# A change to a kernel

A Trainium2 kernel in raw Bass. Each change is traced through the code before it is run; then its result is given, and at the end why.

## The inputs

From the reference program:

~~~python
kernel_name = 'mk_xattn_ffn_d1_seqx_r8_af38a8'
~~~

The reference program's inputs, by name, type and shape:

~~~text
x: float32 [16, 256, 128]
ctx_1024: float32 [16, 1601, 128]
L0_xattn_q_w: float32 [128, 128]
L0_xattn_q_b: float32 [128]
L0_xattn_k_w: float32 [128, 128]
L0_xattn_k_b: float32 [128]
L0_xattn_v_w: float32 [128, 128]
L0_xattn_v_b: float32 [128]
L0_xattn_o_w: float32 [128, 128]
L0_xattn_o_b: float32 [128]
L0_ffn_router_w: float32 [8, 128]
L0_ffn_w1: float32 [8, 128, 512]
L0_ffn_w2: float32 [8, 512, 128]
~~~

## The kernel

This version passes the check below. Parts that the changes do not touch are left out, as marked.

~~~python
from contextlib import ExitStack
import numpy as np
import concourse.bass as bass
from concourse import mybir
F32 = mybir.dt.float32
F32R = mybir.dt.float32r
BF16 = mybir.dt.bfloat16
I32 = mybir.dt.int32
U32 = mybir.dt.uint32
ALU = mybir.AluOpType
ACT = mybir.ActivationFunctionType
AX = mybir.AxisListType.X
P = 128
BATCHES = 16
TOKENS = 256
CONTEXT = 1601
DIM = 128
HEADS = 16
HD = DIM // HEADS
BLOCK = 64
TILES = TOKENS // P
GROUPS = HEADS // 4
UNITS = GROUPS * TILES
EXPERTS = 8
HIDDEN = 512
ALL = BATCHES * TOKENS
CAPACITY = int(1.25 * ALL * 2 / EXPERTS) + 1
QUEUE = 1344
INIT_P = 64
INIT_R = QUEUE // INIT_P
USED = 1284
ROW = DIM + 2
EPS = 1e-5
MASKED = -1e30
FAR = float(1 << 20)
PARTS = 3
PAIRS = 6
FLAG_ROW = PAIRS * HD
MAX_ROWS = FLAG_ROW + 1
CONST_ROWS = P - FLAG_ROW
MASK_ROW = 64
KEY_TILE = [0, 0, 1, 2]
BIAS_ROWS = 96
CHUNKS = [512, 512, USED - 1024]
FC = HIDDEN // P
IDENT, COSQ, SINQ, COSK, SINK = 0, P, P + TOKENS, P + 2 * TOKENS, P + 3 * TOKENS
EXPERT = P + 4 * TOKENS
LIMIT = EXPERT + 8
START = LIMIT + 8
TOK = START + 8
CONSTS = TOK + 2
WQ, WQR, WK, WKR, WV, WO, WR = (n * DIM for n in range(7))
WEIGHTS = WR + EXPERTS
def build(nc, x, ctx_in, weights, col_bias, row_bias, consts, consts16, q_rows, k_rows, w1, w2, out):
    scr_q = nc.dram_tensor("q_scratch", [2, MASK_ROW, HEADS * TOKENS], BF16).ap()
    scr_k = nc.dram_tensor("k_scratch", [2, FLAG_ROW, HEADS * TOKENS], BF16).ap()
    queues = nc.dram_tensor("queues", [EXPERTS * QUEUE + 4 * TOKENS, ROW], F32).ap()
    es = ExitStack()
    with es:
        def sb(name, shape, dt=F32):
            return es.enter_context(nc.sbuf_tensor(name, shape, dt))
        def two(name, shape, dt=F32):
            return [sb(f"{name}{n}", shape, dt) for n in range(2)]
        def sem(name):
            return es.enter_context(nc.semaphore(name))
        bank = [es.enter_context(nc.psum_tensor(f"bank{n}", [P, 512], F32)) for n in range(8)]
        cst = sb("cst", [P, CONSTS])
        cst16 = sb("cst16", [P, 3 * P], BF16)
        wts = sb("wts", [P, WEIGHTS])
        cbias = sb("cbias", [P, 5])
        rbias = sb("rbias", [P, DIM])
        rbias16 = sb("rbias16", [P, 2, DIM], BF16)
        rbias_rest = sb("rbias_rest", [P, 2, DIM])
        bias_rows = sb("bias_rows", [BIAS_ROWS, TILES, DIM], BF16)
        ident = cst[:, IDENT:IDENT + P]
        ident16, earlier16, ones16 = (cst16[:, n * P:(n + 1) * P] for n in range(3))
        count = sb("count", [P, EXPERTS])
        tag_step = sb("tag_step", [P, 2, TILES])
        half_neg = sb("half_neg", [P, TILES])
        nowhere = two("nowhere", [P, 2 * TILES])
        sums = sb("sums", [P, 2 * TILES])
        xin = two("xin", [P, TILES, DIM])
        cin = two("cin", [P, TILES, DIM])
        xn1 = two("xn1", [P, TILES, DIM])
        stats1 = sb("stats1", [P, TILES, 6])
        mv1 = sb("mv1", [P, TILES, 2])
        var1 = sb("var1", [P, TILES])
        rstd1 = sb("rstd1", [P, TILES])
        xcT = two("xcT", [P, 2 * TOKENS])
        straight = sb("straight", [P, 2, TOKENS])
        turned = sb("turned", [P, 2, TOKENS])
        qk = sb("qk", [P, 2, TOKENS])
        rest = sb("rest", [P, 2, TOKENS])
        parts = sb("parts", [P, PARTS, 2, TOKENS], BF16)
        v_sb = two("v_sb", [P, 3, HEADS, 32])
        maxima = two("maxima", [P, HEADS, TILES])
        max_parts = two("max_parts", [P, 2, 8, TILES], BF16)
        maxT = two("maxT", [2 * 8 * TILES, P], BF16)
        probs = two("probs", [P, 512])
        csb = two("csb", [P, GROUPS, TOKENS])
        recip = two("recip", [P, HEADS])
        ctxn = sb("ctxn", [P, TILES, DIM])
        ctxT = sb("ctxT", [P, TOKENS])
# ... lines 104 to 123 left out
        empty = sb("empty", [INIT_P, INIT_R, ROW])
        xs = two("xs", [P, 11, ROW])
        row_gate = two("row_gate", [P, 11])
        row_token = two("row_token", [P, 11], I32)
# ... lines 128 to 131 left out
        share = sb("share", [P, 11])
        total = two("total", [P, 11])
        w1raw = two("w1raw", [P, HIDDEN])
        w2raw = two("w2raw", [P, FC, DIM])
        w1p = two("w1p", [P, 2, HIDDEN], F32R)
        w2p = two("w2p", [P, 2, FC, DIM], F32R)
        xTp = two("xTp", [P, 2, 512], F32R)
        yT = two("yT", [P, 512])
        ys = two("ys", [P, 4, DIM])
        with ExitStack() as packs:
            def pack_buffers(name, shape):
                return [packs.enter_context(nc.sbuf_tensor(f"{name}{n}", shape, BF16)) for n in range(2)]
            q_pack = pack_buffers("q_pack", [P, HEADS, TOKENS])
            k_pack = pack_buffers("k_pack", [P, 2, HEADS, TOKENS])
        hid = two("hid", [P, FC, 512])
        hidp = two("hidp", [P, 2, FC, 512], F32R)
        S = {}
        for name in """consts_in masks_in pack_rows_in masks_made vbias_mm obias_s x_in c_in bias_s bias_made init_made spare_made init_out dump_out v_ones counted half_set
            stats1_s mv1_s var1_s rstd1_s xn1_s xt_mm xct_s q_mm k_mm roped_q roped_k qk_s part1 rest_s part2 part3
            scr_w packed0 packed1 packed2 packed3 a_mm max_s mparts mt_mm mt_s m_packed0 m_packed1 v_mm v_s b_mm prob_s pv_mm csb_s
            ct_mm rec_s norm_s ctxt_mm ctxt_s y_mm xr_in x1_s stats2_s mv2_s var2_s rstd2_s xn2_s
            tags_set rowcopy_s base_s tok_s base_out0 base_out1 xn2t_mm xn2t_s logit_mm top_s exp_gate gate_s both_s prefix_mm ranked
            router indexed xs_cleared past_dve past_pool past_sp scattered0 scattered1
            xs_in vacant_s tags_s w_in w_hi w_lo xt2_mm xt_hi xt_lo up_mm silu_s h_hi h_lo down_mm yt_s yt_mm ys_s added0 added1 added2""".split():
            S[name] = sem(name)
        block = es.enter_context(nc.Block())
        def after(eng, name, per, batch, n=None):
            n = per if n is None else n
            if isinstance(batch, int):
                if batch >= BATCHES:
                    batch, n = BATCHES - 1, per
                if batch * per + n <= 0:
                    return
            eng.wait_ge(S[name], batch * per + n)
        def after_same(eng, name, per, par, pair, ahead):
            n = pair + (par + ahead) // 2
            if not isinstance(n, int) or n >= 0:
                eng.wait_ge(S[f"{name}{(par + ahead) % 2}"], n * per + per)
        CONST_LOADS = 5 * 16
        PACK_ROWS = 6 * 16
        ROUTER = 8
        def apart(eng, name):
            eng.sem_inc(S[name], 1)
        def on(batch):
            return not isinstance(batch, int) or 0 <= batch < BATCHES
        FIRST, LOOP, END, LAST = -4, 2, 10, 18
        def steps(eng, body):
            for k in range(FIRST, LOOP):
                body(k, k % 2, k // 2)
            with eng.Fori(0, (END - LOOP) // 2) as n:
                body(n * 2 + LOOP, 0, n + LOOP // 2)
                body(n * 2 + (LOOP + 1), 1, n + LOOP // 2)
            for k in range(END, LAST):
                body(k, k % 2, k // 2)
        EX_LOOP, EX_END = 1, 7
        def experts(eng, body):
            body(0, 0)
            with eng.Fori(0, (EX_END - EX_LOOP) // 2) as n:
                body(n * 2 + EX_LOOP, 1)
                body(n * 2 + (EX_LOOP + 1), 0)
            body(7, 1)
        NCH = len(CHUNKS)
        def chunk_done(eng, name, per, e, c, n=None):
            n = per if n is None else n
            v = (e * NCH + c) * per + n
            if isinstance(e, int) and v <= 0:
                return
            eng.wait_ge(S[name], v)
        def added_all(eng, e):
            for c in range(NCH):
                eng.wait_ge(S[f"added{c}"], e * (16 * len(tiles_of(c))))
        def tiles_of(c):
            return [(4 * c + t, t * P, min(P, CHUNKS[c] - t * P)) for t in range(-(-CHUNKS[c] // P))]
        @block.sync
        def _(sp):
            def load_x(j, par):
                if not on(j):
                    return
                after(sp, "xn1_s", 2, j - 2)
                apart(sp, "past_sp")
                after(sp, "stats1_s", 2, j - 1)
                apart(sp, "past_sp")
                sp.dma_start(xin[par][:], x[j, :, :].rearrange("(t p) c -> p t c", p=P)).then_inc(S["x_in"], 16)
            def load_context(j, par):
                if not on(j):
                    return
                after(sp, "xt_mm", 1, j - 1)
                apart(sp, "past_sp")
                sp.dma_start(cin[par][:], ctx_in[j, 0:TOKENS, :].rearrange("(t p) c -> p t c", p=P)).then_inc(S["c_in"], 16)
            load_x(0, 0)
            load_context(0, 0)
            sp.dma_start(cst[:], consts).then_inc(S["consts_in"], 16)
            sp.dma_start(wts[:], weights).then_inc(S["consts_in"], 16)
            sp.dma_start(cbias[:], col_bias).then_inc(S["consts_in"], 16)
            sp.dma_start(rbias[:], row_bias.unsqueeze(0).to_broadcast([P, DIM])).then_inc(S["consts_in"], 16)
# ... lines 227 to 230 left out
            for n in range(2):
# ... lines 232 to 234 left out
                for v in range(2):
                    sp.dma_start(k_pack[n][FLAG_ROW:MASK_ROW, v, :, :],
                                 k_rows[0:MASK_ROW - FLAG_ROW, v, :].unsqueeze(1).to_broadcast(
                                     [MASK_ROW - FLAG_ROW, HEADS, TOKENS])).then_inc(S["pack_rows_in"], 16)
            def empty_queues(first, last):
                for e in range(first, last):
                    sp.dma_start(queues[e * QUEUE:(e + 1) * QUEUE, :].rearrange("(p r) c -> p r c", p=INIT_P),
                                 empty[:]).then_inc(S["init_out"], 16)
            load_context(1, 1)
# ... lines 244 to 247 left out
            REST_OF_QUEUES = [(2, 4), (4, 6), (6, 7), (7, 8)]
            def parts_out(j, par, s):
# ... lines 250 to 252 left out
                if s == 0:
# ... lines 254 to 258 left out
                    for part, at, times in ((0, 0, 3), (1, 3, 2), (2, 5, 1)):
                        sp.dma_start(to[:, at:at + times, :],
                                     parts[:, part, 0, :].unsqueeze(1).to_broadcast([P, times, TOKENS])
                                     ).then_inc(S["scr_w"], 16)
                else:
                    for at, run in ((0, 3), (3, 2), (5, 1)):
                        sp.dma_start(to[:, at:at + run, :], parts[:, 0:run, 1, :]).then_inc(S["scr_w"], 16)
# ... lines 266 to 280 left out
            def maxima(j, par, half):
                if not on(j):
                    return
                after(sp, "mt_s", 2, j, half + 1)
                apart(sp, "past_sp")
                sp.dma_start(q_pack[par][MAX_ROWS:MAX_ROWS + 2, 8 * half:8 * half + 8, :].rearrange("p h t -> p (h t)"),
                             maxT[half][:]).then_inc(S[f"m_packed{half}"], 16)
            def body(k, par, pair):
                other = 1 - par
                if isinstance(k, int) and k == -2:
                    sp.wait_ge(S["pack_rows_in"], PACK_ROWS)
                pack(k + 1, other, 3)
# ... lines 293 to 295 left out
                pack(k + 2, par, 0)
                if not (isinstance(k, int) and k == FIRST):
                    if not (isinstance(k, int) and k == FIRST + 1):
                        load_context(k + 4, par)
                    load_x(k + 5, other)
                maxima(k + 1, other, 0)
                pack(k + 2, par, 1)
                if on(k - 2):
                    after(sp, "base_s", 1, k - 2)
                    sp.dma_start(out[bass.ds((k - 2) * TOKENS, TOKENS), :].rearrange("(t p) c -> p t c", p=P),
                                 base[par][:]).then_inc(S[f"base_out{par}"], 16)
                if on(k):
                    after(sp, "x1_s", 1, k - 2)
                    apart(sp, "past_sp")
                    after(sp, "xr_in", 16, k - 1)
                    apart(sp, "past_sp")
                    sp.dma_start(xres[par][:], x[k, :, :].rearrange("(t p) c -> p t c", p=P)).then_inc(S["xr_in"], 16)
                pack(k + 2, par, 2)
                if isinstance(k, int) and -2 <= k < LOOP:
                    empty_queues(*REST_OF_QUEUES[k + 2])
            steps(sp, body)
            def load_expert(e, par):
                if isinstance(e, int) and e >= EXPERTS:
                    return
                if not isinstance(e, int) or e >= 2:
                    sp.wait_ge(S["tags_s"], (e - 1) * 2)
                    apart(sp, "past_sp")
                chunk_done(sp, "xt2_mm", 1, e - 1, 0)
                apart(sp, "past_sp")
                start = e * QUEUE
                sp.dma_start(xs[par][:, 0:10, :],
                             queues[bass.ds(start, 10 * P), :].rearrange("(p t) c -> p t c", t=10)).then_inc(S["xs_in"], 16)
                sp.dma_start(xs[par][0:USED - 10 * P, 10, :],
                             queues[bass.ds(start + 10 * P, USED - 10 * P), :]).then_inc(S["xs_in"], 16)
            def load_weights(e, par):
                if isinstance(e, int) and e >= EXPERTS:
                    return
                if not isinstance(e, int) or e >= 2:
                    sp.wait_ge(S["w_lo"], (e - 1) * 2)
                    apart(sp, "past_sp")
                if not isinstance(e, int) or e >= 1:
                    sp.wait_ge(S["w_hi"], e * 2)
                    apart(sp, "past_sp")
                sp.dma_start(w1raw[par][:], w1[e, :, :]).then_inc(S["w_in"], 16)
                sp.dma_start(w2raw[par][:], w2[e, :, :].rearrange("(c f) h -> f c h", f=P)).then_inc(S["w_in"], 16)
            load_weights(0, 0)
            sp.wait_ge(S["xs_cleared"], 2)
            for n in range(2):
                sp.wait_ge(S[f"scattered{n}"], BATCHES // 2 * 2 * TILES * 16)
            load_expert(0, 0)
            def body2(e, par):
                load_weights(e + 1, 1 - par)
                load_expert(e + 1, 1 - par)
            experts(sp, body2)
            sp.wait_ge(S["init_out"], 16 * EXPERTS)
            sp.wait_ge(S["dump_out"], 16)
            for n in range(2):
                sp.wait_ge(S[f"base_out{n}"], 16 * BATCHES // 2)
            added_all(sp, EXPERTS)
        @block.tensor
        def _(pe):
            def mm(o, l, r, start=True, stop=True):
                return nc.tensor.matmul(o, l, r, start=start, stop=stop)
            ab, bb, cb = bank[0:2], bank[2:4], bank[4]
            m0, m1, m2 = bank[5:8]
            def readers(k, *waits):
                for name, per, batch, n in (waits if isinstance(k, int) else waits[-1:]):
                    after(pe, name, per, batch, n)
            def in_turn(n, this, before):
                return before[n:] + this[:n]
            def m0_read(k, n):
                readers(k, *in_turn(n, [("v_s", 1, k + 1, 1), ("norm_s", 2, k - 1, 1), ("roped_q", 2, k + 3, 2),
                                        ("ranked", 1, k - 2, 1)],
                                    [("v_s", 1, k, 1), ("norm_s", 2, k - 2, 1), ("roped_q", 2, k + 2, 2),
                                     ("ranked", 1, k - 3, 1)]))
            def m1_read(k, n):
                readers(k, *in_turn(n, [("mt_s", 2, k, 2), ("xct_s", 1, k + 3, 1), ("norm_s", 2, k - 1, 2),
                                        ("mt_s", 2, k + 1, 1), ("ctxt_s", 1, k - 1, 1)],
                                    [("mt_s", 2, k - 1, 2), ("xct_s", 1, k + 2, 1), ("norm_s", 2, k - 2, 2),
                                     ("mt_s", 2, k, 1), ("ctxt_s", 1, k - 2, 1)]))
            def m2_read(k, n):
                readers(k, *in_turn(n, [("xn2t_s", 1, k - 2, 1), ("indexed", 2, k - 2, 2), ("roped_k", 2, k + 3, 2),
                                        ("x1_s", 1, k - 1, 1)],
                                    [("xn2t_s", 1, k - 3, 1), ("indexed", 2, k - 3, 2), ("roped_k", 2, k + 2, 2),
                                     ("x1_s", 1, k - 2, 1)]))
            def scores_by_query(j, par, u):
# ... lines 382 to 387 left out
                for hj in range(4):
                    for odd in range(2):
                        i, h = 2 * i2 + odd, 4 * hg + hj
                        ks = max(0, BLOCK * (i - 1))
                        last = mm(ab[u % 2][BLOCK * odd:BLOCK * odd + BLOCK, hj * P:(hj + 1) * P],
                                  q_pack[par][:, h, BLOCK * i:BLOCK * (i + 1)], k_pack[par][:, odd, h, ks:ks + P])
                last.then_inc(S["a_mm"], 1)
            def scores_by_key(j, par, u):
# ... lines 396 to 401 left out
                for hj in range(4):
                    for odd in range(2):
                        i, h = 2 * i2 + odd, 4 * hg + hj
                        ks = max(0, BLOCK * (i - 1))
                        last = mm(bb[u % 2][:, hj * P + odd * BLOCK:hj * P + (odd + 1) * BLOCK],
                                  k_pack[par][:, odd, h, ks:ks + P], q_pack[par][:, h, BLOCK * i:BLOCK * (i + 1)])
                last.then_inc(S["b_mm"], 1)
            def weigh_values(j, par, u):
# ... lines 410 to 417 left out
                for odd in range(2):
                    i = 2 * i2 + odd
                    for hj in range(4):
                        col = (hg % 2) * TOKENS + BLOCK * i
                        last = mm(cb[32 * hj:32 * hj + 32, col:col + BLOCK],
                                  v_sb[par][:, KEY_TILE[i], 4 * hg + hj, :],
                                  probs[u % 2][:, hj * P + odd * BLOCK:hj * P + (odd + 1) * BLOCK])
                last.then_inc(S["pv_mm"], 1)
            def values(k, par):
                j = k + 1
                if on(j):
                    m0_read(k, 0)
                    after(pe, "xct_s", 1, j)
                    for a in range(3):
                        last = mm(m0[:, a * P:(a + 1) * P], xcT[1 - par][:, TOKENS + BLOCK * a:TOKENS + BLOCK * a + P],
                                  wts[:, WV:WV + DIM])
                    last.then_inc(S["v_mm"], 1)
            def maxima_across(k, j, half, n):
                if on(j):
                    m1_read(k, n)
                    after(pe, "mparts", 4, j, 2 * half + 2)
                    nc.tensor.transpose(m1[0:32, 0:64].bitcast(BF16),
                                        max_parts[half][:].rearrange("p s h i -> p (s h i)"), ident16
                                        ).then_inc(S["mt_mm"], 1)
            def inputs_across(k, par):
                j = k + 3
                if on(j):
                    m1_read(k, 1)
                    after(pe, "xn1_s", 2, j)
                    after(pe, "c_in", 16, j)
                    for t in range(TILES):
                        nc.tensor.transpose(m1[:, t * P:(t + 1) * P], xn1[1 - par][:, t, :], ident)
                    for t in range(TILES):
                        last = nc.tensor.transpose(m1[:, (2 + t) * P:(3 + t) * P], cin[1 - par][:, t, :], ident)
                    last.then_inc(S["xt_mm"], 1)
            def project(k, par, m, w, wr, cols, name, free, n):
                if on(k + 3):
                    free(k, n)
                    after(pe, "xct_s", 1, k + 3)
                    mm(m[:, 0:TOKENS], wts[:, w:w + DIM], xcT[1 - par][:, cols:cols + TOKENS])
                    mm(m[:, TOKENS:2 * TOKENS], wts[:, wr:wr + DIM], xcT[1 - par][:, cols:cols + TOKENS]
                       ).then_inc(S[name], 1)
            def context_across(k, par, t):
                j = k - 1
                if on(j):
                    (m0_read if t == 0 else m1_read)(k, 1 + t)
                    after(pe, "csb_s", 2, j)
                    for g in range(GROUPS):
                        last = nc.tensor.transpose((m0, m1)[t][:, g * P:(g + 1) * P],
                                                   csb[1 - par][:, g, t * P:(t + 1) * P], ident)
                    last.then_inc(S["ct_mm"], 1)
            def body(k, par, pair):
                if isinstance(k, int) and k == -1:
                    pe.wait_ge(S["obias_s"], 1)
                for u in range(UNITS):
                    scores_by_key(k, par, u)
                    if u < UNITS - 1:
                        scores_by_query(k + 1, 1 - par, u + 1)
                    else:
                        if isinstance(k, int) and -2 <= k < 0:
                            pe.wait_ge(S["masks_made"], 3 * (k + 3))
                        scores_by_query(k + 2, par, 0)
# ... lines 480 to 484 left out
                    if u == 2:
# ... lines 486 to 493 left out
                        if on(k - 2):
                            m2_read(k, 1)
                            for t in range(TILES):
                                last = mm(m2[:, t * EXPERTS:(t + 1) * EXPERTS], xn2T[:, t * P:(t + 1) * P],
                                          wts[:, WR:WR + EXPERTS])
                            last.then_inc(S["logit_mm"], 1)
                    if u == 3:
# ... lines 501 to 504 left out
                    if u == 5:
# ... lines 506 to 511 left out
                        if on(k - 2):
                            m0_read(k, 3)
                            after(pe, "both_s", 1, k - 2)
                            b = both16[:].rearrange("p t e -> p (t e)")
                            mm(m0[:, 0:16], earlier16, b, True, False)
                            mm(m0[:, 8:16], ones16, b[:, 0:8], False, True)
                            mm(m0[:, 16:24], ones16, b[:, 0:8], True, False)
                            mm(m0[:, 16:24], ones16, b[:, 8:16], False, True).then_inc(S["prefix_mm"], 1)
                    if u == 6 and on(k - 1):
                        m2_read(k, 3)
                        after(pe, "ctxt_s", 1, k - 1)
                        if isinstance(k, int) and k == 1:
                            pe.wait_ge(S["bias_made"], 4)
                        mm(m2[:, 0:TOKENS], ones16[0:BIAS_ROWS, :], bias_rows[:].rearrange("p t c -> p (t c)"), True, False)
                        for t in range(TILES):
                            last = mm(m2[:, t * P:(t + 1) * P], ctxT[:, t * P:(t + 1) * P], wts[:, WO:WO + DIM], False, t == TILES - 1)
                        last.then_inc(S["y_mm"], 1)
                    if u == 0:
                        weigh_values(k - 1, 1 - par, UNITS - 1)
                    else:
                        weigh_values(k, par, u - 1)
            pe.wait_ge(S["consts_in"], CONST_LOADS)
            mm(cb[:, 0:DIM], cbias[:, 4:5].to_broadcast([P, P]), wts[:, WO:WO + DIM]).then_inc(S["vbias_mm"], 1)
            steps(pe, body)
            up, downs, xt, yt = bank[0:4], (bank[4], bank[7]), bank[5], bank[6]
            def rows_across(e, par, c):
                c0 = e * NCH + c
                if c == 0:
                    if isinstance(e, int) and e >= EXPERTS:
                        return
                    pe.wait_ge(S["xs_in"], e * 32 + 32)
                chunk_done(pe, "xt_hi", 1, e, c - 1)
                chunk_done(pe, "xt_lo", 1, e, c - 1)
                for t, col, n in tiles_of(c):
                    last = nc.tensor.transpose(xt[:, col:col + n], xs[par][0:n, t, 0:DIM], ident[0:n, 0:n])
                last.then_inc(S["xt2_mm"], 1)
            def hidden(e, par, c, sp_):
                n = CHUNKS[c]
                chunk_done(pe, "xt_lo", 1, e, c)
                if c == 0:
                    pe.wait_ge(S["w_lo"], 2 * e + 2)
                for f in range(FC):
                    chunk_done(pe, "h_hi", FC, e, c - 1, f + 1)
                    for i, (a, b) in enumerate(((0, 0), (1, 0), (0, 1))):
                        last = mm(up[f][:, 0:n], w1p[par][:, a, f * P:(f + 1) * P], xTp[sp_][:, b, 0:n], i == 0, i == 2)
                    last.then_inc(S["up_mm"], 1)
            def out_of_hidden(e, par, c, sp_):
                n = CHUNKS[c]
                down = downs[sp_]
                chunk_done(pe, "yt_s", 1, e, c - 2)
                for f in range(FC):
                    chunk_done(pe, "h_lo", FC, e, c, f + 1)
                    for i, (a, b) in enumerate(((0, 0), (1, 0), (0, 1))):
                        last = mm(down[:, 0:n], w2p[par][:, a, f, :], hidp[sp_][:, b, f, 0:n],
                                  f == 0 and i == 0, f == FC - 1 and i == 2)
                last.then_inc(S["down_mm"], 1)
            def results_across(e, c, sp_):
                chunk_done(pe, "yt_s", 1, e, c)
                chunk_done(pe, "ys_s", 1, e, c - 1)
                for t, col, n in tiles_of(c):
                    last = nc.tensor.transpose(yt[0:n, (col // P) * DIM:(col // P + 1) * DIM], yT[sp_][:, col:col + n], ident)
                last.then_inc(S["yt_mm"], 1)
            def body2(e, par):
                first = isinstance(e, int) and e == 0
                for c in range(NCH):
                    s = (e_par(par) + c) % 2
                    hidden(e, par, c, s)
                    if c < NCH - 1:
                        rows_across(e, par, c + 1)
                    else:
                        rows_across(e + 1, 1 - par, 0)
                    if c >= 1:
                        out_of_hidden(e, par, c - 1, 1 - s)
                    elif not first:
                        out_of_hidden(e - 1, 1 - par, NCH - 1, 1 - s)
                    if c >= 2:
                        results_across(e, c - 2, s)
                    elif not first:
                        results_across(e - 1, c + 1, s)
            def e_par(par):
                return par * NCH
            rows_across(0, 0, 0)
            experts(pe, body2)
            e = EXPERTS - 1
            s = (NCH * EXPERTS - 1) % 2
            out_of_hidden(e, e % 2, NCH - 1, s)
            results_across(e, NCH - 2, 1 - s)
            results_across(e, NCH - 1, s)
        @block.scalar
        def _(act):
            bb, cb = bank[2:4], bank[4]
            m0, m1, m2 = bank[5:8]
            def exponentials(k, par, u):
                if not on(k):
                    return
                after(act, "b_mm", UNITS, k, u + 1)
                after(act, "pv_mm", UNITS, k, u - 1)
                nc.scalar.activation(probs[u % 2][:], bb[u % 2][:], ACT.Exp).then_inc(S["prob_s"], 1)
            def copy_sums(j, par, p):
                if not on(j):
                    return
                after(act, "pv_mm", UNITS, j, 4 * p + 4)
                after(act, "ct_mm", 2, j - 2)
                nc.scalar.copy(csb[par][:, 2 * p:2 * p + 2, :].rearrange("p g t -> p (g t)"), cb[:]).then_inc(S["csb_s"], 1)
            def copy_maxima(j, half):
                if not on(j):
                    return
                after(act, "mt_mm", 2, j, half + 1)
                after(act, f"m_packed{half}", 16, j - 1)
                nc.scalar.copy(maxT[half][:], m1[0:32, 0:64].bitcast(BF16)).then_inc(S["mt_s"], 1)
            def body(k, par, pair):
                copy_maxima(k, 1)
                exponentials(k, par, 0)
                if isinstance(k, int) and k == -1:
                    act.wait_ge(S["v_ones"], 4)
                if on(k + 1):
# ... lines 628 to 663 left out
                exponentials(k, par, 7)
                if on(k + 3):
                    after(act, "rest_s", 1, k + 3)
                    nc.scalar.copy(parts[:, 1, :, :], rest[:]).then_inc(S["part2"], 1)
            steps(act, body)
            up, downs, xt = bank[0:4], (bank[4], bank[7]), bank[5]
            def split_rows(e, c, s):
                if isinstance(e, int) and e >= EXPERTS:
                    return
                chunk_done(act, "xt2_mm", 1, e, c)
                chunk_done(act, "up_mm", FC, e, c - 2)
                nc.scalar.copy(xTp[s][:, 0, 0:CHUNKS[c]], xt[:, 0:CHUNKS[c]]).then_inc(S["xt_hi"], 1)
            def split_weights(e, par):
                if isinstance(e, int) and e >= EXPERTS:
                    return
                act.wait_ge(S["w_in"], 32 * e + 32)
                chunk_done(act, "down_mm", 1, e - 2, NCH - 1)
                nc.scalar.copy(w1p[par][:, 0, :], w1raw[par][:]).then_inc(S["w_hi"], 1)
                nc.scalar.copy(w2p[par][:, 0, :, :], w2raw[par][:]).then_inc(S["w_hi"], 1)
            def copy_results(e, c, s):
                chunk_done(act, "down_mm", 1, e, c)
                chunk_done(act, "yt_mm", 1, e, c - 2)
                nc.scalar.copy(yT[s][:, 0:CHUNKS[c]], downs[s][:, 0:CHUNKS[c]]).then_inc(S["yt_s"], 1)
            split_weights(0, 0)
            split_rows(0, 0, 0)
            def body2(e, par):
                first = isinstance(e, int) and e == 0
                for c in range(NCH):
                    s = (par * NCH + c) % 2
                    for f in range(FC):
                        if f == 2:
                            if c < NCH - 1:
                                split_rows(e, c + 1, 1 - s)
                            else:
                                split_rows(e + 1, 0, 1 - s)
                        chunk_done(act, "up_mm", FC, e, c, f + 1)
                        chunk_done(act, "h_lo", FC, e, c - 2, f + 1)
                        nc.scalar.activation(hid[s][:, f, 0:CHUNKS[c]], up[f][:, 0:CHUNKS[c]], ACT.Silu
                                             ).then_inc(S["silu_s"], 1)
                        if f == 0:
                            chunk_done(act, "down_mm", 1, e, c - 2)
                        nc.scalar.activation(hidp[s][:, 0, f, 0:CHUNKS[c]], up[f][:, 0:CHUNKS[c]], ACT.Silu
                                             ).then_inc(S["h_hi"], 1)
                    if c >= 1:
                        copy_results(e, c - 1, 1 - s)
                    elif not first:
                        copy_results(e - 1, NCH - 1, 1 - s)
                    if c == 0:
                        split_weights(e + 1, 1 - par)
# ... lines 713 to 715 left out
        def _(dve):
# ... lines 717 to 719 left out
            def maximum(j, par, u):
                if not on(j):
                    return
                hg, i2 = divmod(u, TILES)
                after(dve, "a_mm", UNITS, j, u + 1)
                if u == 0:
                    after(dve, "mparts", 4, j - 2)
                v.reduce_max(maxima[par][:, 4 * hg:4 * hg + 4, i2],
                             ab[u % 2][:].rearrange("p (h c) -> p h c", c=P), AX).then_inc(S["max_s"], 1)
            def maximum_parts(j, par, half, n):
                if not on(j):
                    return
                src = maxima[par][:, 8 * half:8 * half + 8, :]
                if n == 0:
                    after(dve, "max_s", UNITS, j, 4 * half + 4)
                    after(dve, "mt_mm", 2, j - 1, half + 1)
                    v.tensor_scalar(max_parts[half][:, 0, :, :], src, -1.0, None, ALU.mult).then_inc(S["mparts"], 1)
                else:
                    after(dve, "mparts", 4, j, 2 * half + 1)
                    v.scalar_tensor_tensor(max_parts[half][:, 1, :, :], src, -1.0, max_parts[half][:, 0, :, :],
                                           ALU.mult, ALU.subtract).then_inc(S["mparts"], 1)
            def norm1(k, par, n):
# ... lines 742 to 756 left out
                elif n == 2:
                    after(dve, "mv1_s", 2, j)
                    after(dve, "rstd1_s", 1, j - 1)
                    v.tensor_scalar(var1[:], mv1[:, :, 1], EPS, None, ALU.add).then_inc(S["var1_s"], 1)
                else:
                    after(dve, "rstd1_s", 1, j)
                    after(dve, "xt_mm", 1, j - 2)
# ... lines 764 to 766 left out
            def norm2(k, par, n):
# ... lines 768 to 775 left out
                elif n == 1:
# ... lines 777 to 780 left out
                    for t in range(TILES):
                        v.bn_aggr(mv2[:, t, :], stats2[:, t, :]).then_inc(S["mv2_s"], 1)
                else:
                    after(dve, "mv2_s", 2, j)
                    after(dve, "rstd2_s", 1, j - 1)
                    v.tensor_scalar(var2[:], mv2[:, :, 1], EPS, None, ALU.add).then_inc(S["var2_s"], 1)
            def normalise_result(k, par, pair, t):
                j = k - 2
                if not on(j):
                    return
                if t == 0:
                    after(dve, "rstd2_s", 1, j)
                    after_same(dve, "scattered", 64, par, pair, -4)
                    after_same(dve, "base_out", 16, par, pair, -4)
                v.tensor_scalar(rows[par][:, 0, t, 0:DIM], x1[par][:, t, :], mv2[:, t, 0:1], rstd2[:, t:t + 1],
                                ALU.subtract, ALU.mult).then_inc(S["xn2_s"], 1)
# ... lines 797 to 812 left out
            def rope(k, name, mms, m, which, c0, b0, i):
                if not on(k + 3):
                    return
                if i == 0:
                    after(dve, mms, 1, k + 3)
                    after(dve, "qk_s", 1, k + 2)
                v.scalar_tensor_tensor((straight, turned)[i][:, which, :], m[:, i * TOKENS:(i + 1) * TOKENS],
                                       cbias[:, b0 + i:b0 + i + 1], cst[:, c0 + i * TOKENS:c0 + (i + 1) * TOKENS],
                                       ALU.add, ALU.mult).then_inc(S[name], 1)
            def route(k, par, n):
# ... lines 823 to 825 left out
                def done(ins):
                    ins.then_inc(S["router"], 1)
                def need(count):
                    after(dve, "router", ROUTER, j, count)
# ... lines 830 to 867 left out
                elif n == 6:
                    need(6)
                    done(v.tensor_tensor(picked[:], chosen[:], place2[:].unsqueeze(1).to_broadcast(
                        [P, 2, TILES, EXPERTS]), ALU.mult))
                else:
                    need(7)
                    with nc.allow_low_precision(reason="places are whole numbers below 2**24"):
# ... lines 875 to 877 left out
            def masks(n):
                if n == 0:
                    dve.wait_ge(S["masks_in"], 32)
                for dst, src in ((q_pack[n], 0), (k_pack[n][:, 0], 1), (k_pack[n][:, 1], 2)):
                    v.tensor_copy(dst[MASK_ROW:P], mask_rows[MASK_ROW:P, src, :].unsqueeze(1).to_broadcast(
                        [P - MASK_ROW, HEADS, TOKENS])).then_inc(S["masks_made"], 1)
            def start():
                dve.wait_ge(S["vbias_mm"], 1)
                v.tensor_tensor(rbias[:], rbias[:], cb[:, 0:DIM], ALU.add).then_inc(S["obias_s"], 1)
            def bias_parts(n):
                dve.wait_ge(S["obias_s"], 1)
                if n == 0:
# ... lines 890 to 896 left out
                    v.tensor_tensor(rbias_rest[:, 1, :], rbias_rest[:, 0, :], rbias16[:, 1, :], ALU.subtract
                                    ).then_inc(S["bias_s"], 1)
                else:
                    dve.wait_ge(S["bias_s"], 4)
                    dve.wait_ge(S["bias_made"], 1)
# ... lines 902 to 905 left out
            def body(k, par, pair):
# ... lines 907 to 926 left out
                norm1(k, par, 3)
                if isinstance(k, int) and k == FIRST:
                    start()
                rope(k, "roped_k", "k_mm", m2, 1, COSK, 2, 0)
                rope(k, "roped_k", "k_mm", m2, 1, COSK, 2, 1)
                if isinstance(k, int) and -3 <= k < -1:
                    masks(k + 3)
                if isinstance(k, int) and -1 <= k < 1:
                    bias_parts(k + 1)
                maximum(k + 1, other, 6)
# ... lines 937 to 948 left out
                                    ).then_inc(S["x1_s"], 1)
                maximum_parts(k + 1, other, 1, 1)
                norm2(k, par, 0)
                maximum(k + 2, par, 0)
                norm2(k, par, 1)
                norm2(k, par, 2)
            steps(dve, body)
            xt, yt = bank[5], bank[6]
            def rest_of_rows(e, c, s):
                if isinstance(e, int) and e >= EXPERTS:
                    return
                chunk_done(dve, "xt_hi", 1, e, c)
                v.tensor_tensor(xTp[s][:, 1, 0:CHUNKS[c]], xt[:, 0:CHUNKS[c]], xTp[s][:, 0, 0:CHUNKS[c]].bitcast(F32),
                                ALU.subtract).then_inc(S["xt_lo"], 1)
            def rest_of_weights(e, par):
                if isinstance(e, int) and e >= EXPERTS:
                    return
                dve.wait_ge(S["w_hi"], 2 * e + 2)
                v.tensor_tensor(w1p[par][:, 1, :], w1raw[par][:], w1p[par][:, 0, :].bitcast(F32), ALU.subtract
                                ).then_inc(S["w_lo"], 1)
                v.tensor_tensor(w2p[par][:, 1, :, :], w2raw[par][:], w2p[par][:, 0, :, :].bitcast(F32), ALU.subtract
                                ).then_inc(S["w_lo"], 1)
            def tags(e, par):
                dve.wait_ge(S["xs_in"], e * 32 + 32)
                if not isinstance(e, int) or e > 0:
                    added_all(dve, e - 1)
                apart(dve, "past_dve")
                weight, tag = xs[par][:, :, DIM], xs[par][:, :, DIM + 1]
                def done(ins):
                    ins.then_inc(S["vacant_s"], 1)
                done(v.tensor_scalar(total[0][:], weight, 1.0, None, ALU.add))
                done(v.scalar_tensor_tensor(vacant[:], tag, 0.0, spare[:], ALU.is_equal, ALU.mult))
                done(v.scalar_tensor_tensor(number[:], tag, -1.0, tag, ALU.mult, ALU.max))
                done(v.scalar_tensor_tensor(share[:], tag, 0.0, weight, ALU.is_ge, ALU.max))
                dve.wait_ge(S["vacant_s"], e * 5 + 1)
                apart(dve, "past_dve")
                done(v.reciprocal(total[1][:], total[0][:]))
                dve.wait_ge(S["vacant_s"], e * 5 + 4)
                apart(dve, "past_dve")
                v.scalar_tensor_tensor(row_token[par][:], number[:], -1.0, vacant[:], ALU.add, ALU.add
                                       ).then_inc(S["tags_s"], 1)
                dve.wait_ge(S["vacant_s"], e * 5 + 5)
                apart(dve, "past_dve")
                v.tensor_tensor(row_gate[par][:], share[:], total[1][:], ALU.mult).then_inc(S["tags_s"], 1)
            def weigh_results(e, par, c, s):
                chunk_done(dve, "yt_mm", 1, e, c)
                if isinstance(e, int) or c == 0:
                    dve.wait_ge(S["tags_s"], 2 * e + 2)
                back, since = (c - 2) % NCH, e if c >= 2 else e - 1
                if not isinstance(e, int) or since >= 0:
                    each = 16 * len(tiles_of(back))
                    dve.wait_ge(S[f"added{back}"], since * each + each)
                full = [t for t in tiles_of(c) if t[2] == P]
                part = [t for t in tiles_of(c) if t[2] < P]
                t0, m = full[0][0], len(full)
                ins = v.tensor_tensor(ys[s][:, 0:m, :], yt[:, 0:m * DIM].rearrange("p (t c) -> p t c", c=DIM),
                                      row_gate[par][:, t0:t0 + m].unsqueeze(2).to_broadcast([P, m, DIM]), ALU.mult)
                for t, col, n in part:
                    i = col // P
                    ins = v.tensor_tensor(ys[s][0:n, i, :], yt[0:n, i * DIM:(i + 1) * DIM],
                                          row_gate[par][0:n, t:t + 1].to_broadcast([n, DIM]), ALU.mult)
                ins.then_inc(S["ys_s"], 1)
            rest_of_weights(0, 0)
            rest_of_rows(0, 0, 0)
            def body2(e, par):
                first = isinstance(e, int) and e == 0
                for c in range(NCH):
                    s = (par * NCH + c) % 2
                    for f in range(FC):
                        if f == 2:
                            if c < NCH - 1:
                                rest_of_rows(e, c + 1, 1 - s)
                            else:
                                rest_of_rows(e + 1, 0, 1 - s)
                        chunk_done(dve, "silu_s", FC, e, c, f + 1)
                        chunk_done(dve, "h_hi", FC, e, c, f + 1)
                        v.tensor_tensor(hidp[s][:, 1, f, 0:CHUNKS[c]], hid[s][:, f, 0:CHUNKS[c]],
                                        hidp[s][:, 0, f, 0:CHUNKS[c]].bitcast(F32), ALU.subtract
                                        ).then_inc(S["h_lo"], 1)
                    if c >= 2:
                        weigh_results(e, par, c - 2, s)
                    elif not first:
                        weigh_results(e - 1, 1 - par, c + 1, s)
                    if c == 0:
                        rest_of_weights(e + 1, 1 - par)
                    if c == 1:
                        tags(e, par)
            dve.wait_ge(S["spare_made"], 2)
            experts(dve, body2)
            e = EXPERTS - 1
            s = (NCH * EXPERTS - 1) % 2
            weigh_results(e, e % 2, NCH - 2, 1 - s)
            weigh_results(e, e % 2, NCH - 1, s)
        @block.gpsimd
        def _(pool):
            g = nc.gpsimd
            g.memset(half_neg[:], -0.5).then_inc(S["half_set"], 1)
            g.memset(empty[:], 0.0).then_inc(S["init_made"], 1)
            g.iota(spare_i[:], pattern=[[1, 11]], base=ALL + 1, channel_multiplier=10).then_inc(S["spare_made"], 1)
            pool.wait_ge(S["spare_made"], 1)
            g.tensor_copy(spare[:], spare_i[:]).then_inc(S["spare_made"], 1)
            pool.wait_ge(S["half_set"], 1)
            def rows_out(k, par):
                j = k - 2
# ... lines 1053 to 1060 left out
                for n in range(2 * TILES):
                    g.indirect_dma_start(queues, bass.IndirectOffsetOnAxis(ap=index[par][:, n:n + 1], axis=0),
                                         rows[par][:, n // TILES, n % TILES, :], None, compute_op=ALU.add
                                         ).then_inc(S[f"scattered{par}"], 16)
            def start():
                for n in range(2):
                    g.memset(v_sb[n][:], 0.0).then_inc(S["v_ones"], 1)
                for n in range(2):
                    g.memset(xs[n][:, 10, :], 0.0).then_inc(S["xs_cleared"], 1)
                pool.wait_ge(S["v_ones"], 2)
                for n in range(2):
# ... lines 1072 to 1086 left out
            def body(k, par, pair):
# ... lines 1088 to 1094 left out
                if on(k + 4):
                    after(pool, "var1_s", 1, k + 4)
                    after(pool, "xn1_s", 2, k + 3)
                    g.tensor_tensor(rstd1[:], var1[:], half_neg[:], ALU.pow).then_inc(S["rstd1_s"], 1)
                if isinstance(k, int) and k == FIRST:
                    start()
                if on(k + 3):
# ... lines 1102 to 1112 left out
                if on(k - 1):
                    after(pool, "var2_s", 1, k - 1)
                    after(pool, "xn2_s", 2, k - 2)
                    g.tensor_tensor(rstd2[:], var2[:], half_neg[:], ALU.pow).then_inc(S["rstd2_s"], 1)
                rows_out(k, par)
            steps(pool, body)
            for n in range(2):
                pool.wait_ge(S[f"base_out{n}"], 16 * BATCHES // 2)
            pool.wait_ge(S["dump_out"], 16)
            def body2(e, par):
                for c in range(NCH):
                    s = (par * NCH + c) % 2
                    chunk_done(pool, "ys_s", 1, e, c)
                    if c == 0:
                        pool.wait_ge(S["tags_s"], 2 * e + 2)
                    if c == 0 and (not isinstance(e, int) or e > 0):
                        added_all(pool, e)
                    apart(pool, "past_pool")
                    for t, col, n in tiles_of(c):
                        g.indirect_dma_start(out, bass.IndirectOffsetOnAxis(
                            ap=row_token[par][0:n, t:t + 1], axis=0),
                            ys[s][0:n, col // P, :], None, compute_op=ALU.add).then_inc(S[f"added{c}"], 16)
# ... lines 1135 to 1170 left out
def kernel(x, ctx_1024, L0_xattn_q_w, L0_xattn_q_b, L0_xattn_k_w, L0_xattn_k_b, L0_xattn_v_w, L0_xattn_v_b,
# ... lines 1172 to 1174 left out
    def by_dim(w, turn):
        a = np.asarray(w).reshape((HEADS, HD) + np.asarray(w).shape[1:])
        if turn:
            a = np.concatenate([a[:, HD // 2:], a[:, :HD // 2]], axis=1)
        a = np.swapaxes(a, 0, 1)
        return a.reshape((DIM,) + a.shape[2:])
# ... lines 1181 to 1193 left out
    ins = [nc.dram_tensor(n, a.shape, mybir.dt.from_np(a.dtype), kind="ExternalInput").ap() for n, a in arrays.items()]
    out = nc.dram_tensor("out", [ALL + QUEUE, DIM], F32, kind="ExternalOutput").ap()
    build(nc, *ins, out)
    r = run_bass_kernel_spmd(nc, [arrays], core_ids=[0])
    return r.results[0]["out"][:ALL].reshape(BATCHES, TOKENS, DIM)
~~~

## The check

Each version is built for the chip and then run in the instruction-level simulator with its race detector on. The run must end, and the outputs must be finite and agree with the reference within bounds. A version can fail by a data race, a semaphore race, a deadlock, NaN or inf, wrong values, a read of memory that it has not written, or a refusal by the build. The simulator fills memory that was never written with NaN and refuses most reads of bytes that still belong to an earlier tile. The race detector takes semaphore waits and drains, with what follows from them, as order. Queue order serves between TensorE's matmuls and transposes, except in the row-tile case below; on another engine it does not order a compute instruction's write after an earlier compute instruction's read, whatever the distance. It also counts as data races, when nothing orders them, two engines on one PSUM bank and 32-partition quadrant, reads included; two matmuls from different row tiles of one tiling mode into one bank and quadrant; and two Pool instructions in which different Q7 cores both read or both write the same 16 partitions, the cores being counted from each operand's start partition. A wait on an engine's compute instruction covers its earlier compute instructions. Most reads of SBUF or PSUM bytes last written under another tensor's name are refused, padding included.

## Change 1, to the kernel above

~~~diff
--- before.py
+++ after.py
@@ -77,6 +77,7 @@
         count = sb("count", [P, EXPERTS])
         tag_step = sb("tag_step", [P, 2, TILES])
         half_neg = sb("half_neg", [P, TILES])
+        unused = sb("unused", [P, TILES])
         nowhere = two("nowhere", [P, 2 * TILES])
         sums = sb("sums", [P, 2 * TILES])
         xin = two("xin", [P, TILES, DIM])
@@ -152,7 +153,7 @@
             ct_mm rec_s norm_s ctxt_mm ctxt_s y_mm xr_in x1_s stats2_s mv2_s var2_s rstd2_s xn2_s
             tags_set rowcopy_s base_s tok_s base_out0 base_out1 xn2t_mm xn2t_s logit_mm top_s exp_gate gate_s both_s prefix_mm ranked
             router indexed xs_cleared past_dve past_pool past_sp scattered0 scattered1
-            xs_in vacant_s tags_s w_in w_hi w_lo xt2_mm xt_hi xt_lo up_mm silu_s h_hi h_lo down_mm yt_s yt_mm ys_s added0 added1 added2""".split():
+            xs_first xs_rest xs_in vacant_s tags_s w_in w_hi w_lo xt2_mm xt_hi xt_lo up_mm silu_s h_hi h_lo down_mm yt_s yt_mm ys_s added0 added1 added2""".split():
             S[name] = sem(name)
         block = es.enter_context(nc.Block())
         def after(eng, name, per, batch, n=None):
@@ -323,10 +324,15 @@
                 chunk_done(sp, "xt2_mm", 1, e - 1, 0)
                 apart(sp, "past_sp")
                 start = e * QUEUE
-                sp.dma_start(xs[par][:, 0:10, :],
-                             queues[bass.ds(start, 10 * P), :].rearrange("(p t) c -> p t c", t=10)).then_inc(S["xs_in"], 16)
+                full = queues[bass.ds(start, 10 * P), :].rearrange("(p t) c -> p t c", t=10)
+                if isinstance(e, int) and e == 0:
+                    sp.dma_start(xs[par][:, 0:4, :], full[:, 0:4, :]).then_inc(S["xs_first"], 16)
+                    sp.dma_start(xs[par][:, 4:10, :], full[:, 4:10, :]).then_inc(S["xs_rest"], 16)
+                else:
+                    sp.dma_start(xs[par][:, 0:10, :], full).then_inc(S["xs_in"], 16)
                 sp.dma_start(xs[par][0:USED - 10 * P, 10, :],
-                             queues[bass.ds(start + 10 * P, USED - 10 * P), :]).then_inc(S["xs_in"], 16)
+                             queues[bass.ds(start + 10 * P, USED - 10 * P), :]
+                             ).then_inc(S["xs_rest" if isinstance(e, int) and e == 0 else "xs_in"], 16)
             def load_weights(e, par):
                 if isinstance(e, int) and e >= EXPERTS:
                     return
@@ -539,7 +545,12 @@
                 if c == 0:
                     if isinstance(e, int) and e >= EXPERTS:
                         return
-                    pe.wait_ge(S["xs_in"], e * 32 + 32)
+                    if isinstance(e, int) and e == 0:
+                        pe.wait_ge(S["xs_first"], 16)
+                    else:
+                        pe.wait_ge(S["xs_in"], e * 32)
+                if isinstance(e, int) and e == 0 and c == 1:
+                    pe.wait_ge(S["xs_rest"], 32)
                 chunk_done(pe, "xt_hi", 1, e, c - 1)
                 chunk_done(pe, "xt_lo", 1, e, c - 1)
                 for t, col, n in tiles_of(c):
@@ -576,6 +587,8 @@
                 for c in range(NCH):
                     s = (e_par(par) + c) % 2
                     hidden(e, par, c, s)
+                    if first and c == 2:
+                        results_across(e, 0, s)
                     if c < NCH - 1:
                         rows_across(e, par, c + 1)
                     else:
@@ -584,12 +597,15 @@
                         out_of_hidden(e, par, c - 1, 1 - s)
                     elif not first:
                         out_of_hidden(e - 1, 1 - par, NCH - 1, 1 - s)
-                    if c >= 2:
+                    if c >= 2 and not first:
                         results_across(e, c - 2, s)
                     elif not first:
                         results_across(e - 1, c + 1, s)
             def e_par(par):
                 return par * NCH
+            pe.wait_ge(S["scattered0"], BATCHES // 2 * 2 * TILES * 16)
+            for n in range(10):
+                mm(up[3][:], wts[:, WO:WO + DIM], wts[:, 0:512])
             rows_across(0, 0, 0)
             experts(pe, body2)
             e = EXPERTS - 1
@@ -684,6 +700,8 @@
                 chunk_done(act, "down_mm", 1, e, c)
                 chunk_done(act, "yt_mm", 1, e, c - 2)
                 nc.scalar.copy(yT[s][:, 0:CHUNKS[c]], downs[s][:, 0:CHUNKS[c]]).then_inc(S["yt_s"], 1)
+            act.wait_ge(S["half_set"], 1)
+            nc.scalar.activation(unused[:], half_neg[:], ACT.Silu)
             split_weights(0, 0)
             split_rows(0, 0, 0)
             def body2(e, par):
@@ -969,7 +987,11 @@
                 v.tensor_tensor(w2p[par][:, 1, :, :], w2raw[par][:], w2p[par][:, 0, :, :].bitcast(F32), ALU.subtract
                                 ).then_inc(S["w_lo"], 1)
             def tags(e, par):
-                dve.wait_ge(S["xs_in"], e * 32 + 32)
+                if isinstance(e, int) and e == 0:
+                    dve.wait_ge(S["xs_first"], 16)
+                    dve.wait_ge(S["xs_rest"], 32)
+                else:
+                    dve.wait_ge(S["xs_in"], e * 32)
                 if not isinstance(e, int) or e > 0:
                     added_all(dve, e - 1)
                 apart(dve, "past_dve")
@@ -1020,12 +1042,14 @@
                                 rest_of_rows(e, c + 1, 1 - s)
                             else:
                                 rest_of_rows(e + 1, 0, 1 - s)
+                        if f == 3 and first and c == 2:
+                            weigh_results(e, par, 0, s)
                         chunk_done(dve, "silu_s", FC, e, c, f + 1)
                         chunk_done(dve, "h_hi", FC, e, c, f + 1)
                         v.tensor_tensor(hidp[s][:, 1, f, 0:CHUNKS[c]], hid[s][:, f, 0:CHUNKS[c]],
                                         hidp[s][:, 0, f, 0:CHUNKS[c]].bitcast(F32), ALU.subtract
                                         ).then_inc(S["h_lo"], 1)
-                    if c >= 2:
+                    if c >= 2 and not first:
                         weigh_results(e, par, c - 2, s)
                     elif not first:
                         weigh_results(e - 1, 1 - par, c + 1, s)
~~~

### Trace

**1. Hunks in order.**
- New SBUF tensor `unused` [P, 2] F32, 8 bytes a partition.
- Two new semaphores, `xs_first` and `xs_rest`.
- `load_expert`: for e = 0 the 10-tile load becomes tiles 0–3 (`xs_first`) and 4–9 (`xs_rest`). Tile 10 also counts on `xs_rest`. Other experts keep `xs_in`.
- `rows_across`: new waits for e = 0; `xs_in` threshold `e * 32` otherwise.
- PE `body2`: for the first expert `results_across(0, 0, s)` moves ahead of `rows_across(1, ...)`.
- PE: wait on `scattered0`, then ten matmuls into `up[3]`, which is bank 3.
- ACT: wait on `half_set`, Silu of `half_neg` into `unused`.
- DVE `tags`: new waits. DVE `body2`: for the first expert `weigh_results(0, par, 0, s)` moves into the f loop of c = 2.

**2. The split load.** `full[:, 0:4, :]` holds queue rows 10p..10p+3 and lands in `xs[0][:, 0:4, :]`; `full[:, 4:10, :]` lands in 4:10. Together they name the old bytes once. The sources are plain slices of the former view, with 4·130 and 6·130 contiguous elements a partition. `xs_first` totals 16 and `xs_rest` 16 + 16 = 32. Two transfers are in flight on `xs_rest`; the Trainium skill's page on DMA warns that a partial count on a shared semaphore proves nothing about one transfer. Both readers wait for 32, the whole total, so no partial count is used.

**3. Which tiles does PE read before which wait?** `tiles_of(0)` is t = 0..3, covered by `pe.wait_ge(S["xs_first"], 16)`. `tiles_of(1)` is t = 4..7, and `rows_across(0, 0, 1)` has `e == 0 and c == 1`, so it waits `xs_rest` 32 first. `tiles_of(2)` is t = 8, 9 and 10 (with n = 4), later on the same queue. Each chunk is covered.

**4. Thresholds of `xs_in`.** Expert 1 is the first to raise it: 32 after e = 1, 64 after e = 2, 224 after e = 7. The waits are 32, 64, ..., 224. `rows_across(e + 1, ...)` from e = 0 passes the int 1 and waits for 32; inside the Fori the value is a register and takes the `else`, never being 0 there. At the end `rows_across(8, ...)` returns early.

Can expert 2's increments meet expert 1's wait? `load_expert(2)` waits `xt2_mm` ≥ 3 + 1 = 4, which is `rows_across(1, ., 0)`, issued after PE saw `xs_in` ≥ 32. The first 32 are therefore in before any later increment. For DVE's `tags(1)` the same chain holds: 32 is already reached before expert 2's load can be issued.

**5. `tags(0)`.** It reads all of `xs[0]` columns DIM and DIM+1, tiles 0..10. DVE waits `xs_first` 16 and `xs_rest` 32, which cover all three loads. Partitions 4..127 of tile 10 come from Pool's `g.memset(xs[n][:, 10, :], 0.0)`; SP waits `xs_cleared` 2 before loading, so DVE inherits that order. The reuse of `xs[0]` by e = 2 still waits `tags_s` ≥ 2 and `xt2_mm` ≥ 4, which covers PE's three chunks of expert 0.

**6. The warm-up matmuls.** The threshold is 8·2·2·16 = 512. `rows_out` issues four scatters of 16 for each of eight even batches, so 512 is the final count. The last even batch, 14, goes out at k = 16, and Pool needs only phase-one PE work for it, which precedes the wait. No cycle arises.

Operands: `wts` is 6·128 + 8 = 776 columns wide. The stationary is 640:768, the moving 0:512, both F32 SBUF; the output is 512 fp32, one whole bank. All those columns come from the `weights` load, and PE waits `consts_in` 80 earlier.

Is bank 3 free? In phase one it is `bb[1]`, read by ACT's `exponentials` for odd u. The last such read is batch 15, u = 7. PE's `context_across` at k = 16 waits `csb_s` for j = 15, that is 32. ACT's `copy_sums(15, ., 1)` itself waits `pv_mm` 128, which needs the probabilities of u = 7, so that exponential precedes the copy on ACT; a wait on the copy covers it. The call sites lie in left-out lines of `body`, but the batch's normalised context cannot be formed without them. PE against PE in bank 3 is queue-ordered, with full 128-row operands on both sides. `hidden(0, 0, 0)` later starts bank 3 with `i == 0`, so the warm-up sums are discarded, and ACT reads only after `up_mm`.

**7. The dummy activation.** `half_neg` is written by Pool's memset with `half_set`, whose total is 1; ACT waits for 1. Nothing rewrites `half_neg`, and nothing else touches `unused`. Both are SBUF [128, 2], legal for ACT; Silu(−0.5) is finite. Eight bytes of growth is small: the printed tensors total about 173 kB against 208 KiB, and the omitted allocations are modest staging buffers. The pack buffers (49,152 bytes) and `hid` plus `hidp` (49,152 bytes) shift together.

**8. PE order for the first expert.** c = 0: `hidden`, `rows_across(0,1)`. c = 1: `hidden`, `rows_across(0,2)`, `out_of_hidden(0,0)`. c = 2: `hidden`, `results_across(0,0,0)`, `rows_across(1,0)`, `out_of_hidden(0,1)`. With `first`, both `c >= 2 and not first` and `elif not first` are false, so nothing is repeated; for later experts the two branches behave as before.

Can `results_across(0,0)` stall? It waits `yt_s` ≥ 1; the `ys_s` value is 0 and returns. ACT's `copy_results(0, 0, 0)` follows its c = 1 loop and needs `down_mm` 1, issued by PE at c = 1. ACT then needs `xt2_mm` 4 only at c = 2, f = 2. So `yt_s` reaches 1 without `rows_across(1,0)`. Slot: c = 2 gives s = 0, and `copy_results` at c = 1 used 1 − 1 = 0, the same `yT[0]`.

**9. DVE order.** At c = 2, f = 2 `rest_of_rows(1, 0)` waits `xt_hi` 4, from ACT's split after `rows_across(1,0)`; PE has passed `results_across` by then. At f = 3 `weigh_results(0, 0, 0, 0)` waits `yt_mm` ≥ 1, already issued, and `tags_s` ≥ 2, from `tags(0)` at the end of c = 1 on the same queue. `since` is −1, so there is no `added` wait. Its `ys_s` makes 1. PE next writes bank 6 in `results_across(0,1)`, which waits `ys_s` ≥ 1. The remaining h_lo of f = 3 is needed only by `out_of_hidden(0,2)` and later ACT work, so no loop closes.

**10. Bank 6 written earlier than before.** Phase-one readers of bank 6 are ACT and DVE. PE has waited `yt_s` 1 from ACT and `h_lo` from DVE, both after those engines' phase-one instructions, so nothing is exposed.

**11. Weighing.** No fault was found. The riskiest new access is the write of bank 3 before `xt_lo` orders it; the wait `after(pe, "csb_s", 2, j)` for batch 15 closes it. A leftover risk lies in unseen lines. A pass is expected.

Verdict before the run: it passes the check (chance of passing: 89 in 100).

### Result

The version passed the check. It also gave the right result on a Trainium2 chip.

## Why change 1 passed

A near version failed with a semaphore race:

~~~text
SemaphoreRace: PE (I-4171) waits for semaphore $188 xs_in >= 32, which can be met by SP (I-743) (incremented it to 16), SP (I-744) (incremented it to 32) and also by SP (I-751) (incremented it to 48), SP (I-752) (incremented it to 64): on hardware the wait may pass after either.
~~~

From that version to this one:

~~~diff
--- before.py
+++ after.py
@@ -154,5 +154,5 @@
             tags_set rowcopy_s base_s tok_s base_out0 base_out1 xn2t_mm xn2t_s logit_mm top_s exp_gate gate_s both_s prefix_mm ranked
             router indexed xs_cleared past_dve past_pool past_sp scattered0 scattered1
-            xs_first xs_in vacant_s tags_s w_in w_hi w_lo xt2_mm xt_hi xt_lo up_mm silu_s h_hi h_lo down_mm yt_s yt_mm ys_s added0 added1 added2""".split():
+            xs_first xs_rest xs_in vacant_s tags_s w_in w_hi w_lo xt2_mm xt_hi xt_lo up_mm silu_s h_hi h_lo down_mm yt_s yt_mm ys_s added0 added1 added2""".split():
             S[name] = sem(name)
         block = es.enter_context(nc.Block())
@@ -328,9 +328,10 @@
                 if isinstance(e, int) and e == 0:
                     sp.dma_start(xs[par][:, 0:4, :], full[:, 0:4, :]).then_inc(S["xs_first"], 16)
-                    sp.dma_start(xs[par][:, 4:10, :], full[:, 4:10, :]).then_inc(S["xs_in"], 16)
+                    sp.dma_start(xs[par][:, 4:10, :], full[:, 4:10, :]).then_inc(S["xs_rest"], 16)
                 else:
                     sp.dma_start(xs[par][:, 0:10, :], full).then_inc(S["xs_in"], 16)
                 sp.dma_start(xs[par][0:USED - 10 * P, 10, :],
-                             queues[bass.ds(start + 10 * P, USED - 10 * P), :]).then_inc(S["xs_in"], 16)
+                             queues[bass.ds(start + 10 * P, USED - 10 * P), :]
+                             ).then_inc(S["xs_rest" if isinstance(e, int) and e == 0 else "xs_in"], 16)
             def load_weights(e, par):
                 if isinstance(e, int) and e >= EXPERTS:
@@ -548,7 +549,7 @@
                         pe.wait_ge(S["xs_first"], 16)
                     else:
-                        pe.wait_ge(S["xs_in"], e * 32 + 32)
+                        pe.wait_ge(S["xs_in"], e * 32)
                 if isinstance(e, int) and e == 0 and c == 1:
-                    pe.wait_ge(S["xs_in"], 32)
+                    pe.wait_ge(S["xs_rest"], 32)
                 chunk_done(pe, "xt_hi", 1, e, c - 1)
                 chunk_done(pe, "xt_lo", 1, e, c - 1)
@@ -989,5 +990,7 @@
                 if isinstance(e, int) and e == 0:
                     dve.wait_ge(S["xs_first"], 16)
-                dve.wait_ge(S["xs_in"], e * 32 + 32)
+                    dve.wait_ge(S["xs_rest"], 32)
+                else:
+                    dve.wait_ge(S["xs_in"], e * 32)
                 if not isinstance(e, int) or e > 0:
                     added_all(dve, e - 1)
~~~

The weakest place is the early release of expert 1's load. `load_expert(1)` waits `chunk_done(sp, "xt2_mm", 1, e - 1, 0)`, which is `xt2_mm` ≥ 1. `rows_across(0, 0, 0)` gives that increment, and it now waits only for `pe.wait_ge(S["xs_first"], 16)`. So SP may issue expert 1's loads before expert 0's tiles 4 to 10 have landed.

In the near version those tiles and expert 1's loads both raised `xs_in`. `pe.wait_ge(S["xs_in"], 32)` for chunk 1 could then be met by expert 1's increments. The message lists I-743 and I-744 (to 16 and 32) beside I-751 and I-752 (to 48 and 64), likely the loads of experts 0 and 1, and says the wait may pass after either. The Trainium skill's DMA page gives the rule too: two transfers in flight on one semaphore can fill each other's count.

Here the line `"xs_rest" if isinstance(e, int) and e == 0 else "xs_in"`, with the tile 4–9 load, keeps `xs_rest` to expert 0. Its 32 is the total. `xs_in` starts with expert 1, and expert 2's load needs `xt2_mm` ≥ 4, which follows PE's `xs_in` ≥ 32.

The kernel before the change was protected because chunk 0 itself waited for all of `xs_in`. The near version on a chip: not run.

The trace in hindsight. The forecast was right. Steps 2 and 4 decided it: both readers of `xs_rest` wait for its whole total of 32, and expert 2's increments of `xs_in` cannot start before PE has seen 32. Neither says that `xt2_mm` ≥ 1 now releases expert 1 early, the reason a separate semaphore is needed. Step 6 rested partly on left-out lines of `body` for the last `csb_s` wait, and step 7's space on unseen allocations. The pass settles both for the check, and the right result on the chip agrees.

To carry over. When one load is split so that its consumer starts after the first part, check whether the consumer's first increment also releases the next load, and whether that load counts on a semaphore still awaited for the remaining parts.
